# A change to a kernel

A Trainium2 kernel in Tile for eight cores. Each change is traced through the code before it is run; then its result is given, and at the end why.

## The inputs

From the reference program:

~~~python
kernel_name = 'mk_xattn_ffn_d2_seqx_r8_9f516b'
~~~

The reference program's inputs, by name, type and shape, before any split over the cores:

~~~text
x: bfloat16 [128, 64, 128]
ctx_1024: bfloat16 [128, 64, 128]
L0_ffn_w1: bfloat16 [512, 128]
L0_ffn_conv_w: bfloat16 [512, 1, 3]
L0_ffn_conv_b: bfloat16 [512]
L0_ffn_w2: bfloat16 [128, 512]
L1_ffn_w1: bfloat16 [512, 128]
L1_ffn_w2: bfloat16 [128, 512]
~~~

## The kernel

This version passes the check below. Parts that the changes do not touch are left out, as marked.

~~~python
import numpy as np
from concourse import mybir, bass
from concourse.libnrt import PhysicalAddress, get_dma_mask_from_physical as dma_mask, logical_to_physical_core_id as l2p
from concourse.kernels.custom_comms.operand import DstId, remote_transfer
BF = mybir.dt.bfloat16
F32 = mybir.dt.float32
F16 = mybir.dt.float16
ACT = mybir.ActivationFunctionType
ALU = mybir.AluOpType
AX = mybir.AxisListType
ENG = mybir.EngineType
B = 16
NT = 8
H = 512
MAGIC = 1536.0
AFLOOR = 1e-5 * 1e-5 ** 0.5
SAFE_SSQ = 225.0
PHASES = [("gelu_t", (0, 1, 2, 3)), ("silu", (0, 1, 2, 3)), ("exp", (0, 1, 2, 3)), ("gelu", (0, 1, 2, 3))]
BIAS = [[664, -1147, -2000, -2865], [0, -1000, -2000, -3000], [0, -1000, -2000, -3000], [0, -1000, -2219, -3000]]
FB, FT = 3000.0, 0.0
WARM = 0.65
MODE_NS = 300.0
FILL_FROM, FILL_WARM, FILL_TO, FILL_COLS = 700.0, 7200.0, 62000.0, 4200
LOAD_D, LOAD_A = 1.19, 0.94
def input_shard_spec():
    s = (("core_a", "core_b", "hbm"), None, None)
    return {"x": s, "ctx_1024": s}
def _tables():
    import ml_dtypes
    bf = ml_dtypes.bfloat16
    p = np.arange(128)
    t = (p % 64).astype(np.float64)
    d = np.arange(128)
    f = 1.0 / 10000.0 ** (2.0 * (d % 4) / 8.0)
    ang = t[:, None] * f[None, :]
    cos = np.cos(ang)
    sin = np.sin(ang) * np.where(d % 8 < 4, -1.0, 1.0)[None, :]
    ident = np.eye(128)
    slope = 2.0 ** (-(2 * np.arange(8)[None, :] + (p // 64)[:, None] + 1) / 2.0)
    w = np.exp(slope * ((p % 64)[:, None] - 63.0))[:, :, None] * ((p // 64)[:, None, None] == np.arange(2))
    w = np.repeat(w.reshape(128, 16), 8, axis=1)
    cst = np.concatenate([ident, cos, sin, w], axis=1).astype(np.float32).astype(bf)
    mask = (((p // 8) % 4)[:, None] == np.arange(4)[None, :]).astype(np.float32)
    slopes = 2.0 ** (-(np.arange(16) + 1) / 2.0)
    rel = np.arange(64)[None, :] - t[:, None]
    rows = np.concatenate([cos[:64, :8].reshape(-1), sin[:64, :8].reshape(-1), slopes, [np.e]])
    rows = np.concatenate([np.repeat(rows[None], 128, axis=0), rel, np.full((128, 1), -1.0)], axis=1).astype(np.float32)
    return cst, ident.astype(np.float16), mask, rows
class Op:
    __slots__ = ("i", "alts", "preds", "succs", "alloc", "frees", "prio", "start", "fin", "pick", "table", "left", "bias", "at", "feeds", "phase", "cols", "mode")
class Sched:
    LOAD = {"D": LOAD_D, "A": LOAD_A}
    LAT = {"D": 75, "A": 150, "P": 70, "T": 200, "X": 0, "O": 0}
    def __init__(self, units):
        self.ops, self.wr, self.rd = [], {}, {}
        self.units = {k: [(0.0, u) for u in v] for k, v in units.items()}
        self.holder = {}
    def add(self, alts, r=(), w=(), alloc=None, free=(), table=None, bias=0.0, at=0.0, g=None, cols=None, mode="n"):
        o = Op()
        if alts[0][0] == "T":
            o_cols = alts[0][1] / 0.833 if cols is None else cols
            alts = [("T", alts[0][1] * WARM, alts[0][2])]
        o.cols = o_cols if alts[0][0] == "T" else 0
        o.mode = mode
        o.i, o.alts, o.alloc, o.frees, o.table, o.bias, o.at = len(self.ops), alts, alloc, list(free), table, bias, at
        o.phase = None if table is None else next(i for i, p in enumerate(PHASES) if p[0] == table and g in p[1])
        o.preds, o.succs = set(), []
        for k in r:
            o.preds.update(self.wr.get(k, ()))
        for k in w:
            o.preds.update(self.wr.get(k, ()))
            o.preds.update(self.rd.get(k, ()))
        for k in r:
            self.rd.setdefault(k, []).append(o)
        for k in w:
            if k in r or not self.rd.get(k):
                self.wr.setdefault(k, []).append(o)
            else:
                self.wr[k] = [o]
            self.rd[k] = []
        o.preds.discard(o)
        self.ops.append(o)
        return o
    def lat(self, a, b):
        if a == b:
            return 127 if a == "D" else (100 if a == "A" else 0)
        return self.LAT[a] + (50 if b == "T" else 0)
# ... lines 88 to 166 left out
    def fillers(self, pe):
        out, done, end, last = [], [], FILL_FROM, None
# ... lines 169 to 198 left out
        return out
def dv(n, mode=1, ptr=0):
    return 62 + n / (0.96 * mode) + 67 * ptr
def ac(n, psum=True, ap=0):
    return (51 if psum else 93) + 0.833 * n + 93 * ap
def pl(n):
    return 340 + 0.62 * n
def kernel(tc, ins, outs):
    nc = tc.nc
    V, S, G, T = nc.vector, nc.scalar, nc.gpsimd, nc.tensor
    x, ctx, out = ins["x"], ins["ctx_1024"], outs[0]
    U, NG = 2, 4
    UD = U * 128
    cst_np, id16_np, mask_np, rows_np = _tables()
    with tc.sbuf_pool(name="sb", bufs=1) as sb, tc.psum_pool(name="ps", bufs=1) as ps:
        def st(shape, dt, name):
            return sb.tile(shape, dt, name=name)
        def gt(shape, dt, name):
            return [sb.tile(shape, dt, name=f"{name}{g}") for g in range(NG)]
        pa_ = [ps.tile([128, 512], F32, name=f"pa{i}") for i in range(3)]
        pb_ = [ps.tile([128, 512], F32, name=f"pb{i}") for i in range(4)]
        spare = ps.tile([128, 512], F32, name="spare")
        sch = Sched({"A": pa_, "B": pb_})
        add, unit = sch.add, sch.holder
        busy = st([128, 640], BF, "busy")
        sch.fill = lambda n, mode: T.matmul(spare[0:64 if mode == "v" else 128, 0:n], busy[:, 0:64 if mode == "v" else 128], busy[:, 128:128 + n],
                                            start=True, stop=True)
        xs = gt([128, U, 128], BF, "xs")
        ctk = st([128, NT, 128], BF, "ctk")
        cst = st([128, 512], BF, "cst")
        mask = st([128, 4], F32, "mask")
        id16 = st([128, 128], F16, "id16")
        wsrc = [ins["L0_ffn_w1"], ins["L0_ffn_w2"], ins["L1_ffn_w1"], ins["L1_ffn_w2"]]
        wt = [st([128, 512], BF, f"w{i}") for i in range(4)]
        cwB = st([128, 1536], BF, "cwB")
        cb = st([128, 512], BF, "cb")
        cbs = st([128, 512], BF, "cbs")
        cdup = st([128, B, 128], BF, "cdup")
        ident, cosT, sinT = cst[:, 0:128], cst[:, 128:256], cst[:, 256:384]
        w8 = cst[:, 384:512].rearrange("p (h e) -> p h e", e=8)
        def load_x(g):
            nc.sync.dma_start(out=xs[g][:], in_=x[g * 2 * U:(g + 1) * 2 * U].rearrange("(k b) i d -> (b i) k d", b=2))
        def load_w(i):
            src = wsrc[i][:].rearrange("(p c) d -> p (c d)", c=4) if i % 2 == 0 else wsrc[i][:]
            nc.sync.dma_start(out=wt[i][:], in_=src)
        def load_cdup():
            for h in range(2):
                nc.sync.dma_start(out=cdup[64 * h:64 * h + 64], in_=ctx[:].rearrange("b j d -> j b d"))
        def X(at, fn, key):
            add([("X", 0.001, fn)], w=[key], at=at)
        ld = nc.sync.dma_start
        X(2330, lambda: load_x(0), ("xs", 0))
        X(2660, lambda: ld(out=cst[:], in_=nc.inline_tensor(cst_np, name="cst_c")[:]), "cst")
        X(3080, lambda: load_x(1), ("xs", 1))
        X(4550, lambda: ld(out=ctk[:], in_=ctx[:].rearrange("(k b) i d -> (b i) k d", b=2)), "ctk")
        X(4950, lambda: load_w(0), ("wt", 0))
        X(5300, lambda: load_x(2), ("xs", 2))
        X(5650, lambda: load_x(3), ("xs", 3))
        X(5950, lambda: ld(out=id16[:], in_=nc.inline_tensor(id16_np, name="id16_c")[:]), "id16")
        X(6990, lambda: ld(out=cwB[:], in_=ins["L0_ffn_conv_w"][:].rearrange("o a k -> a (o k)").to_broadcast([128, 1536])), "cwB")
        X(7400, lambda: ld(out=cb[:], in_=ins["L0_ffn_conv_b"][:].rearrange("(a o) -> a o", a=1).to_broadcast([128, 512])), "cb")
        X(7770, lambda: load_w(1), ("wt", 1))
        X(7900, lambda: ld(out=mask[:], in_=nc.inline_tensor(mask_np, name="mask_c")[:]), "mask")
        X(8190, lambda: load_w(2), ("wt", 2))
        X(8590, lambda: load_w(3), ("wt", 3))
        X(11500, load_cdup, "cdup")
        rows_c = nc.inline_tensor(rows_np, name="rows_c")
        mhalf = st([128, U], F32, "mhalf")
        ones1 = st([128, 128], BF, "ones1")
        m1536 = st([128, 1], F32, "m1536")
        p1536 = st([128, 1], F32, "p1536")
        hBD = gt([128, U, 128], BF, "hBD")
        xqP = gt([128, 3, 2 * U, 64], BF, "xqP")
        VBD = st([128, B, 8, 18], BF, "VBD")
        onesf = st([128, 128], F32, "onesf")
        KBD = st([128, B, 4, 64], BF, "KBD")
        def small_consts():
            V.memset(mhalf[:], -0.5)
            V.memset(busy[:], 1.0)
            V.memset(ones1[:], 1.0)
            V.memset(m1536[:], -MAGIC)
            V.memset(p1536[:], MAGIC)
        def first_table():
            S.activation(warm[:], mhalf[:], ACT.Gelu_apprx_tanh)
        warm = st([128, U], F32, "warm")
        add([("D", 450, small_consts)], w=["mhalf", "ones1", "m1536"], bias=1e5)
        add([("A", 1500, first_table)], r=["mhalf"], w=["warm"], bias=2e5)
        for g in range(NG):
            add([("D", 200, lambda g=g: V.memset(hBD[g][:], 0.0))], w=[("hBD", g, 0), ("hBD", g, 1)], bias=9e4)
            def pads(g=g):
                V.memset(xqP[g][:, 0, :, 0:1], 0.0)
                V.memset(xqP[g][:, 2, :, 63:64], 0.0)
            add([("D", 130, pads)], w=[("pad", g)], bias=8e4)
        add([("P", 135, lambda: G.memset(onesf[:], 1.0))], w=["onesf"], bias=1e5)
        def P2(ap):
            return ap.rearrange("p a b -> p (a b)")
        def bfu(key):
            return unit[key][:].bitcast(BF)
        def hfu(key):
            return unit[key][:].bitcast(F16)
        def alt(dn, an, fd, fa):
            return [("D", dn, fd), ("A", an, fa)]
        ctT = st([128, NT, 128], BF, "ctT")
        for hf in range(2):
            def tr(hf=hf):
                for k in range(4):
                    T.transpose(bfu(("ctT", hf))[:, k * 128:(k + 1) * 128], ctk[:, hf * 4 + k, :], ident)
            add([("T", 428, tr)], r=["ctk", "cst"], w=[("pctT", hf)], alloc=("B", ("ctT", hf)))
            o = P2(ctT[:, hf * 4:hf * 4 + 4, :])
            add(alt(331, 478, lambda o=o, hf=hf: V.tensor_copy(out=o, in_=bfu(("ctT", hf))[:, 0:512]),
                    lambda o=o, hf=hf: S.copy(o, bfu(("ctT", hf))[:, 0:512])),
                r=[("pctT", hf)], w=[("ctT", hf)], free=[("ctT", hf)])
        def stats(src, sk, tag, g, bias, ic=None):
            stt = st([128, U, 6], F32, f"st_{tag}{g}")
            mv = st([128, U, 2], F32, f"mv_{tag}{g}")
# ... lines 314 to 322 left out
                add([("P", 182, lambda: G.tensor_scalar(out=ve[:], in0=mv[:, :, 1], scalar1=1e-5, scalar2=None, op0=ALU.add)),
                     ("D", 70, lambda: V.tensor_scalar(out=ve[:], in0=mv[:, :, 1], scalar1=1e-5, scalar2=None, op0=ALU.add))],
                    r=mvk, w=[("ve", tag, g)], bias=bias)
            else:
                add([("P", 345, lambda: G.tensor_scalar(out=ve[:], in0=mv[:, :, 1], scalar1=iv2[:, ic:ic + 1], scalar2=ev2[:, ic:ic + 1],
                                                        op0=ALU.mult, op1=ALU.add))],
                    r=mvk + [("iv2", ic), ("ev2", ic)], w=[("ve", tag, g)], bias=bias)
            add([("P", 345 + 160 * U, lambda: G.tensor_tensor(out=rs[:], in0=ve[:], in1=mhalf[:], op=ALU.pow))],
                r=[("ve", tag, g), "mhalf"], w=[("rs", tag, g)], bias=bias)
            return mv, rs, mvk
        xr1, xr2, xr3 = (gt([128, U, 128], F32, f"xr{i}_") for i in (1, 2, 3))
        mine = gt([128, U, 128], BF, "mine")
        for g in range(NG):
# ... lines 336 to 338 left out
            for k in range(U):
                add([("D", 223, lambda k=k, g=g, xn=xn, mv=mv, rs=rs: V.tensor_scalar(
                    out=xn[:, k, :], in0=xs[g][:, k, :], scalar1=mv[:, k, 0:1], scalar2=rs[:, k:k + 1],
                    op0=ALU.subtract, op1=ALU.mult))], r=[("xs", g), mvk[k], ("rs", "a", g)], w=[("xn", g, k)], bias=bi)
            def tr(g=g, xn=xn):
                for k in range(U):
                    T.transpose(bfu(("xnT", g))[:, k * 128:(k + 1) * 128], xn[:, k, :], ident)
            add([("T", 214, tr)], r=[("xn", g, k) for k in range(U)] + ["cst"], w=[("pxnT", g)], alloc=("B", ("xnT", g)), bias=bi)
            xnT = st([128, U, 128], BF, f"xnT1_{g}")
            add(alt(dv(UD, 2), ac(UD), lambda g=g, xnT=xnT: V.tensor_copy(out=P2(xnT[:]), in_=bfu(("xnT", g))[:, 0:UD]),
                    lambda g=g, xnT=xnT: S.copy(P2(xnT[:]), bfu(("xnT", g))[:, 0:UD])),
                r=[("pxnT", g)], w=[("xnT", g)], free=[("xnT", g)], bias=bi)
            def zmm(g=g, xnT=xnT):
                pz = unit[("z", g)]
                for k in range(U):
                    T.matmul(pz[:, k * 128:(k + 1) * 128], ctT[:, g * U + k, :], xnT[:, k, :], start=True, stop=True)
            add([("T", 240, zmm)], r=[("xnT", g), ("ctT", g // 2)], w=[("pz", g)], alloc=("B", ("z", g)), bias=bi)
            gz = st([128, U, 128], BF, f"gz{g}")
            add([("A", ac(UD), lambda g=g, gz=gz: S.activation(P2(gz[:]), unit[("z", g)][:, 0:UD], ACT.Gelu_apprx_tanh))],
                r=[("pz", g)], w=[("gz", g)], table="gelu_t", bias=bi, g=g)
            for b in range(2):
                def hm(b=b, g=g, gz=gz):
                    sl = slice(64 * b, 64 * b + 64)
                    V.tensor_tensor(out=hBD[g][sl, :, 64 * b:64 * b + 64], in0=gz[sl, :, sl],
                                    in1=unit[("z", g)][sl, 0:UD].rearrange("p (a b) -> p a b", a=U)[:, :, sl], op=ALU.mult)
                add([("D", dv(U * 64), hm)], r=[("gz", g), ("pz", g), ("hBD", g, b)], w=[("hBD", g, b)], free=[("z", g)], bias=bi)
            def ymm(g=g):
                for k in range(U):
                    T.matmul(unit[("y", g)][:, k * 128:(k + 1) * 128], hBD[g][:, k, :], ctk[:, g * U + k, :], start=True, stop=True)
            add([("T", 180, ymm)], r=[("hBD", g, 0), ("hBD", g, 1), "ctk"], w=[("py", g)], alloc=("B", ("y", g)), bias=bi)
            add([("D", dv(UD), lambda g=g: V.tensor_tensor(out=P2(xr1[g][:]), in0=unit[("y", g)][:, 0:UD], in1=P2(xs[g][:]), op=ALU.add))],
                r=[("py", g), ("xs", g)], w=[("xr1", g, k) for k in range(U)], free=[("y", g)], bias=bi)
        hqs, hTs = gt([128, U, 512], F16, "hq"), gt([128, U * 4, 128], BF, "hT")
        hids = [gt([128, 512], BF, f"hid{k}_") for k in range(U)]
        asum = st([128, 4], F32, "asum")
        mc, inv, iv2, ev2 = (st([128, 4], F32, n) for n in ("mc", "inv", "iv2", "ev2"))
        wT = [st([128, 4, 128], BF, f"wT{i}") for i in range(4)]
        Wk = st([128, 3, 512], BF, "Wk")
        for i in range(4):
            jk = hids[i % 2][2 + i // 2]
            add([("A", 613, lambda i=i, jk=jk: S.activation(jk[:], wt[i][:], ACT.Abs, accum_out=asum[:, i:i + 1]))],
                r=[("wt", i)], w=[("asum", i)])
        for ws in ((0,), (1,), (2, 3)):
            sl = slice(ws[0], ws[-1] + 1)
            add([("T", 216, lambda sl=sl, ws=ws: T.matmul(unit[("tot", ws)][:, 0:len(ws)], onesf[:], asum[:, sl], start=True, stop=True))],
                r=[("asum", i) for i in ws] + ["onesf"], w=[("ptot", ws)], alloc=("B", ("tot", ws)))
            add([("D", 70, lambda sl=sl, ws=ws: V.tensor_scalar(out=mc[:, sl], in0=unit[("tot", ws)][:, 0:len(ws)], scalar1=1.0 / 65536.0,
                                                               scalar2=1e-5, op0=ALU.mult, op1=ALU.max))],
                r=[("ptot", ws)], w=[("mc", i) for i in ws], free=[("tot", ws)])
            add([("D", 81, lambda sl=sl: V.reciprocal(out=inv[:, sl], in_=mc[:, sl]))], r=[("mc", ws[0])], w=[("inv", i) for i in ws])
            if ws[0] != 1:
                add([("P", 150, lambda sl=sl: G.tensor_tensor(out=iv2[:, sl], in0=inv[:, sl], in1=inv[:, sl], op=ALU.mult))],
                    r=[("inv", ws[0])], w=[("iv2", ws[0])])
                add([("P", 345, lambda sl=sl: G.tensor_scalar(out=ev2[:, sl], in0=iv2[:, sl], scalar1=1e-5, scalar2=0.0, op0=ALU.mult, op1=ALU.add))],
                    r=[("iv2", ws[0])], w=[("ev2", ws[0])])
            for i in ws:
                tr_ = tq = st([128, 512], F16, f"tr{i}")
                def rnd(eng, i=i, tr_=tr_):
                    eng.tensor_scalar(out=tr_[:], in0=wt[i][:], scalar1=inv[:, i:i + 1], scalar2=MAGIC, op0=ALU.mult, op1=ALU.add)
                add([("D", 263, lambda rnd=rnd: rnd(V)), ("P", 659, lambda rnd=rnd: rnd(G))], r=[("wt", i), ("inv", i)], w=[("trd", i)])
                add([("D", 197, lambda tq=tq, tr_=tr_: V.tensor_scalar(out=tq[:], in0=tr_[:], scalar1=MAGIC + 1, scalar2=MAGIC - 1,
                                                                    op0=ALU.min, op1=ALU.max))], r=[("trd", i)], w=[("tt", i)])
                def tr(i=i, t=tq):
                    tv = t[:].rearrange("p (c d) -> p c d", c=4) if i % 2 == 0 else t[:].rearrange("p (o c) -> p c o", c=4)
                    for c in range(4):
                        T.transpose(hfu(("wT", i))[:, c * 128:(c + 1) * 128], tv[:, c, :], id16[:])
                add([("T", 428, tr)], r=[("tt", i), "id16"], w=[("pwT", i)], alloc=("B", ("wT", i)))
                sg = -1.0 if i % 2 == 0 else 1.0
                add(alt(331, 571, lambda i=i, sg=sg: V.tensor_scalar(out=P2(wT[i][:]), in0=hfu(("wT", i))[:, 0:512], scalar1=-MAGIC, scalar2=sg,
                                                                    op0=ALU.add, op1=ALU.mult),
                        lambda i=i, sg=sg: S.activation(P2(wT[i][:]), hfu(("wT", i))[:, 0:512], ACT.Identity,
                                                        bias=(m1536 if sg > 0 else p1536)[:], scale=sg)),
                    r=[("pwT", i), "m1536"], w=[("wT", i)], free=[("wT", i)])
                if i == 0:
                    cwv = cwB[:].rearrange("q (p c k) -> q k c p", c=4, k=3)
                    for k in range(3):
                        def wk(eng, k=k):
                            eng.tensor_tensor(out=Wk[:, k, :].rearrange("q (c p) -> q c p", c=4), in0=wT[0][:], in1=cwv[:, k], op=ALU.mult)
                        add([("D", 602, lambda wk=wk: wk(V)), ("P", 1342, lambda wk=wk: wk(G))],
                            r=[("wT", 0), "cwB"], w=[("Wk", k)])
        add([("P", 660, lambda: G.tensor_scalar(out=cbs[:].rearrange("a (c p) -> a c p", c=4), in0=cb[:].rearrange("a (p c) -> a c p", c=4),
                                                  scalar1=1.0 / 128.0, scalar2=0.0, op0=ALU.mult, op1=ALU.add))], r=["cb"], w=["cbs"])
        def in_quant(g, xin, sk, tag, ic, bi):
            mv, rs, mvk = stats(xin, sk, tag, g, bi, ic)
# ... lines 423 to 425 left out
            for k in range(U):
                add([("A", 293, lambda k=k: S.activation(c[:, k, :], xin[:, k, :], ACT.Identity, bias=mv[:, k, 0:1], scale=-1.0)),
                     ("P", 421, lambda k=k: G.tensor_scalar(out=c[:, k, :], in0=xin[:, k, :], scalar1=-1.0, scalar2=mv[:, k, 0:1],
                                                            op0=ALU.mult, op1=ALU.add))],
                    r=[mvk[k], sk(k)], w=[("c", tag, g, k)], bias=bi)
            ck = [("c", tag, g, k) for k in range(U)]
            add([("D", dv(UD), lambda: V.tensor_reduce(out=a[:], in_=c[:], axis=AX.X, op=ALU.max, apply_absolute_value=True))],
                r=ck, w=[("a", tag, g)], bias=bi)
            add([("D", 70, lambda: V.tensor_scalar(out=e[:], in0=a[:], scalar1=AFLOOR, scalar2=1.0 / 127.0, op0=ALU.max, op1=ALU.mult))],
                r=[("a", tag, g)], w=[("e", tag, g)], bias=bi)
            add([("D", 81, lambda: V.reciprocal(out=s[:], in_=e[:]))], r=[("e", tag, g)], w=[("s", tag, g)], bias=bi)
            for k in range(U):
                def quant(eng, k=k):
                    eng.tensor_scalar(out=u[:, k, :], in0=c[:, k, :], scalar1=s[:, k:k + 1], scalar2=MAGIC, op0=ALU.mult, op1=ALU.add)
                add([("D", 198, lambda quant=quant: quant(V)), ("P", 421, lambda quant=quant: quant(G))],
                    r=[ck[k], ("s", tag, g)], w=[("u", tag, g, k)], bias=bi)
            add([("P", 150, lambda: G.tensor_tensor(out=em[:], in0=e[:], in1=rs[:], op=ALU.mult))],
                r=[("e", tag, g), ("rs", tag, g)], w=[("em", tag, g)], bias=bi)
            return u, em
        def ffn_tail(g, hid, hk, xin, sk, xout, ok, ic, tag, bi):
            a, dq, r, dm = (st([128, U], F32, f"{n}_{tag}{g}") for n in ("ha", "hd", "hr", "hdm"))
            hq, hT = hqs[g], hTs[g]
            for k in range(U):
                add([("D", dv(512), lambda k=k: V.tensor_reduce(out=a[:, k:k + 1], in_=hid[k][:], axis=AX.X, op=ALU.max,
                                                                apply_absolute_value=True))],
                    r=[hk(k)], w=[("ha", tag, g, k)], bias=bi)
            hak = [("ha", tag, g, k) for k in range(U)]
            add([("D", 70, lambda: V.tensor_scalar(out=dq[:], in0=a[:], scalar1=1e-5, scalar2=1.0 / 127.0, op0=ALU.max, op1=ALU.mult))],
                r=hak, w=[("hd", tag, g)], bias=bi)
            add([("D", 81, lambda: V.reciprocal(out=r[:], in_=dq[:]))], r=[("hd", tag, g)], w=[("hr", tag, g)], bias=bi)
            add([("P", 345, lambda: G.tensor_scalar(out=dm[:], in0=dq[:], scalar1=mc[:, ic:ic + 1], scalar2=0.0, op0=ALU.mult, op1=ALU.add)),
                 ("D", 130, lambda: V.tensor_scalar(out=dm[:], in0=dq[:], scalar1=mc[:, ic:ic + 1], scalar2=None, op0=ALU.mult))],
                r=[("hd", tag, g), ("mc", ic)], w=[("hdm", tag, g)], bias=bi)
            for k in range(U):
                def q(eng, k=k):
                    eng.tensor_scalar(out=hq[:, k, :], in0=hid[k][:], scalar1=r[:, k:k + 1], scalar2=MAGIC, op0=ALU.mult, op1=ALU.add)
                add([("P", 659, lambda q=q: q(G)), ("D", 264, lambda q=q: q(V))], r=[hk(k), ("hr", tag, g)], w=[("hq", tag, g, k)], bias=bi)
                uk = ("hT", tag, g, k)
                def tr(k=k, uk=uk):
                    for c in range(4):
                        T.transpose(hfu(uk)[:, c * 128:(c + 1) * 128], hq[:, k, c * 128:(c + 1) * 128], id16[:])
                add([("T", 428, tr)], r=[("hq", tag, g, k), "id16"], w=[("phT", tag, g, k)], alloc=("B", uk), bias=bi)
                o = P2(hT[:, k * 4:k * 4 + 4, :])
                add(alt(331, 571, lambda o=o, uk=uk: V.tensor_scalar(out=o, in0=hfu(uk)[:, 0:512], scalar1=-MAGIC, scalar2=None, op0=ALU.add),
                        lambda o=o, uk=uk: S.activation(o, hfu(uk)[:, 0:512], ACT.Identity, bias=m1536[:])),
                    r=[("phT", tag, g, k), "m1536"], w=[uk], free=[uk], bias=bi)
                pk = ("po", tag, g, k)
                def mm(k=k, pk=pk):
                    for c in range(4):
                        T.matmul(unit[pk][:, 0:128], hT[:, k * 4 + c, :], wT[ic][:, c, :], start=(c == 0), stop=(c == 3))
                add([("T", 450, mm)], r=[uk, ("wT", ic)], w=[("ppo", tag, g, k)], alloc=("B", pk), bias=bi)
                add([("D", 263, lambda k=k, pk=pk: V.scalar_tensor_tensor(out=xout[:, k, :], in0=unit[pk][:, 0:128], scalar=dm[:, k:k + 1],
                                                                          in1=xin[:, k, :], op0=ALU.mult, op1=ALU.add))],
                    r=[("ppo", tag, g, k), sk(k), ("hdm", tag, g)], w=[ok(k)], free=[pk], bias=bi)
        for g in range(NG):
            bi = BIAS[1][g]
            sk = lambda k, g=g: ("xr1", g, k)
            u, em = in_quant(g, xr1[g], sk, "b", 0, bi)
            v = st([128, U, 128], BF, f"v2_{g}")
            for k in range(U):
                def deq(eng, k=k, u=u, v=v, em=em):
                    eng.tensor_scalar(out=v[:, k, :], in0=u[:, k, :], scalar1=-MAGIC, scalar2=em[:, k:k + 1], op0=ALU.add, op1=ALU.mult)
                add([("D", 163, lambda deq=deq: deq(V)), ("P", 700, lambda deq=deq: deq(G))],
                    r=[("u", "b", g, k), ("em", "b", g)], w=[("v", g, k)], bias=bi)
            def tr(g=g, v=v):
                for k in range(U):
                    T.transpose(bfu(("vT", g))[:, k * 128:(k + 1) * 128], v[:, k, :], ident)
            add([("T", 214, tr)], r=[("v", g, k) for k in range(U)] + ["cst"], w=[("pvT", g)], alloc=("B", ("vT", g)), bias=bi)
            def ctr(eng, g=g):
                o = xqP[g][:, 1].rearrange("p b i -> p (b i)")
                eng(o, bfu(("vT", g))[:, 0:UD])
            add(alt(dv(UD, 2), ac(UD), lambda ctr=ctr: ctr(lambda o, i: V.tensor_copy(out=o, in_=i)), lambda ctr=ctr: ctr(S.copy)),
                r=[("pvT", g)], w=[("xq", g, 1)], free=[("vT", g)], bias=bi)
            add([("D", 130, lambda g=g: V.tensor_copy(out=xqP[g][:, 0, :, 1:64], in_=xqP[g][:, 1, :, 0:63])),
                 ("P", 330, lambda g=g: G.tensor_copy(out=xqP[g][:, 0, :, 1:64], in_=xqP[g][:, 1, :, 0:63]))],
                r=[("xq", g, 1), ("pad", g)], w=[("xq", g, 0)], bias=bi)
            add([("D", 130, lambda g=g: V.tensor_copy(out=xqP[g][:, 2, :, 0:63], in_=xqP[g][:, 1, :, 1:64])),
                 ("P", 330, lambda g=g: G.tensor_copy(out=xqP[g][:, 2, :, 0:63], in_=xqP[g][:, 1, :, 1:64]))],
                r=[("xq", g, 1), ("pad", g)], w=[("xq", g, 2)], bias=bi)
            hid = []
            for k in range(U):
                hd = hids[k][g]
                hid.append(hd)
                pk = ("ph", "b", g, k)
                def mm(g=g, k=k, pk=pk):
                    for n, s_ in enumerate((1, 0, 2)):
                        T.matmul(unit[pk][:], xqP[g][:, s_, 2 * k:2 * k + 2, :], Wk[:, s_, :], start=(n == 0), stop=False)
                    T.matmul(unit[pk][:], ones1[:], cbs[:], start=False, stop=True)
                add([("T", 1708, mm)], r=[("xq", g, i) for i in range(3)] + [("Wk", i) for i in range(3)] + ["cbs", "ones1"],
                    w=[pk], alloc=("A", pk), bias=bi)
                add([("A", 478, lambda hd=hd, pk=pk: S.activation(hd[:], unit[pk][:], ACT.Silu))], r=[pk], w=[("hid", "b", g, k)],
                    free=[pk], table="silu", bias=bi, g=g)
            ffn_tail(g, hid, lambda k, g=g: ("hid", "b", g, k), xr1[g], sk, xr2[g], lambda k, g=g: ("xr2", g, k), 1, "b", bi)
        kc = st([128, NT, 128], BF, "kc")
        ks = st([128, NT, 128], BF, "ks")
        def rot(eng, o, i, n, r):
            ov = o.rearrange("p k (h r f) -> p (k h) r f", r=2, f=4)
            iv = i.rearrange("p k (h r f) -> p (k h) r f", r=2, f=4)
            sv = sinT.rearrange("p (h r f) -> p h r f", r=2, f=4)
            eng.tensor_tensor(out=ov[:, :, r, :], in0=iv[:, :, 1 - r, :], in1=sv[:, 0:1, r, :].to_broadcast([128, n * 16, 4]), op=ALU.mult)
        KT = st([128, NT * 128], BF, "KT")
        for hf in range(2):
            sl = slice(hf * 4, hf * 4 + 4)
            add([("P", 1050, lambda sl=sl: G.tensor_tensor(out=kc[:, sl], in0=ctk[:, sl], in1=cosT.unsqueeze(1).to_broadcast([128, 4, 128]), op=ALU.mult))],
                r=["ctk", "cst"], w=[("kc", hf)])
            for r in range(2):
                add([("P", 600, lambda sl=sl, r=r: rot(G, ks[:, sl], ctk[:, sl], 4, r))], r=["ctk", "cst"], w=[("ks", hf, r)])
            def mm(hf=hf):
                pk = unit[("KT", hf)]
                for k in range(4):
                    T.matmul(pk[:, k * 128:(k + 1) * 128], kc[:, hf * 4 + k, :], ident, start=True, stop=False)
                    T.matmul(pk[:, k * 128:(k + 1) * 128], ks[:, hf * 4 + k, :], ident, start=False, stop=True)
            add([("T", 856, mm)], r=[("kc", hf), ("ks", hf, 0), ("ks", hf, 1), "cst"], w=[("pKT", hf)], alloc=("B", ("KT", hf)))
            add([("A", 478, lambda hf=hf: S.copy(KT[:, hf * 512:(hf + 1) * 512], unit[("KT", hf)][:]))], r=[("pKT", hf)], w=[("KT", hf)],
                free=[("KT", hf)])
            for h in range(4):
                bs = slice(hf * 8, hf * 8 + 8)
                ki = KT[:, hf * 512:(hf + 1) * 512].rearrange("p (b j) -> p b j", j=64)
                add([("P", 659, lambda h=h, bs=bs, ki=ki: G.tensor_scalar(out=KBD[:, bs, h, :], in0=ki, scalar1=mask[:, h:h + 1], scalar2=0.0,
                                                                         op0=ALU.mult, op1=ALU.add)),
                     ("A", 613, lambda h=h, bs=bs, ki=ki: S.activation(KBD[:, bs, h, :], ki, ACT.Copy, scale=mask[:, h:h + 1]))],
                    r=[("KT", hf), "mask"], w=[("KBD", hf, h)])
        for h in range(2):
            bs = slice(8 * h, 8 * h + 8)
            vo = VBD[:, bs].rearrange("p b hp (a e) -> p b (hp a) e", e=9)
            add([("P", 2000, lambda bs=bs, vo=vo: G.tensor_tensor(
                out=vo[:, :, :, 0:8], in0=cdup[:, bs].rearrange("p b (h e) -> p b h e", e=8),
                in1=w8.unsqueeze(1).to_broadcast([128, 8, 16, 8]), op=ALU.mult))], r=["cdup", "cst"], w=[("VBD", h, 0)])
            add([("P", 250, lambda vo=vo: G.tensor_copy(out=vo[:, :, :, 8], in_=w8[:, :, 0].unsqueeze(1).to_broadcast([128, 8, 16])))],
                r=["cst"], w=[("VBD", h, 1)])
        vk = [("VBD", h, i) for h in range(2) for i in range(2)]
        ssq = st([128, 1], F32, "ssq")
        big = st([128, 1], F32, "big")
        flag = st([128, 1], mybir.dt.int32, "flag")
        kv = st([128, 64, 128], BF, "kv")
        sqj = kv[:, 0:NT, :].rearrange("p a b -> p (a b)")
        slow = []
        add([("A", 1040, lambda: S.activation(sqj, P2(ctk[:]), ACT.Square, accum_out=ssq[:]))], r=["ctk"], w=["ssq"], bias=FB)
        add([("D", 65, lambda: V.tensor_scalar(out=big[:], in0=ssq[:], scalar1=SAFE_SSQ, scalar2=None, op0=ALU.is_gt))],
            r=["ssq"], w=["big"], bias=FB)
        add([("T", 220, lambda: T.matmul(unit["flag"][:, 0:1], onesf[:], big[:], start=True, stop=True))],
            r=["big", "onesf"], w=["pflag"], alloc=("B", "flag"), bias=FB)
        add([("D", 65, lambda: V.tensor_copy(out=flag[:], in_=unit["flag"][:, 0:1]))], r=["pflag"], w=["flag"], free=["flag"], bias=FB)
        add([("P", 200, lambda: slow.append(nc.values_load(flag[0:1, 0:1], engines=[ENG.Pool, ENG.SP], min_val=0, max_val=128,
                                                           skip_runtime_bounds_check_because="only compared with 0")))],
            r=["flag"], w=["slow"], at=FT, bias=FB)
        xt = st([128, 1106], F32, "xt")
        xS = st([128, U * 16, 64], F32, "xS")
        x1 = st([128, 4096], F32, "x1")
        xq, xl = st([128, U, 128], F32, "xq"), st([128, U * 16], F32, "xl")
        def exact(g, qc, qs, att):
            cs = [xt[:, n * 512:(n + 1) * 512].rearrange("p (j r f) -> p j r f", r=2, f=4) for n in range(2)]
            TT = G.tensor_tensor
            def load(k):
                for b in range(2):
                    nc.sync.dma_start(out=kv[64 * b:64 * b + 64].rearrange("p j d -> p (j d)"),
                                      in_=ctx[(g * U + k) * 2 + b:(g * U + k) * 2 + b + 1].rearrange("o j d -> o (j d)").to_broadcast([64, 8192]))
            def halves(v, n, out):
                while n:
                    TT(out=v[..., 0:n] if n > 1 else out, in0=v[..., 0:n], in1=v[..., n:2 * n], op=ALU.add)
                    n //= 2
# ... lines 587 to 631 left out
        for g in range(NG):
# ... lines 633 to 636 left out
            add([("D", 131, lambda mv=mv, rs=rs, nmr=nmr: V.scalar_tensor_tensor(out=nmr[:], in0=mv[:, :, 0], scalar=-1.0, in1=rs[:],
                                                                              op0=ALU.mult, op1=ALU.mult))],
                r=mvk + [("rs", "c", g)], w=[("nmr", g)], bias=bi)
# ... lines 640 to 643 left out
                     ("P", 421, lambda k=k, g=g, n3=n3, rs=rs, nmr=nmr: G.tensor_scalar(
                         out=n3[:, k, :], in0=xr2[g][:, k, :], scalar1=rs[:, k:k + 1], scalar2=nmr[:, k:k + 1], op0=ALU.mult, op1=ALU.add))],
                    r=[sk(k), ("rs", "c", g), ("nmr", g)], w=[("n3", g, k)], bias=bi)
            n3k = [("n3", g, k) for k in range(U)]
            def cosq(eng, qc=qc, n3=n3):
                eng.tensor_tensor(out=qc[:], in0=n3[:], in1=cosT.unsqueeze(1).to_broadcast([128, U, 128]), op=ALU.mult)
            add([("D", dv(UD, 2), lambda cosq=cosq: cosq(V)), ("P", 590, lambda cosq=cosq: cosq(G))], r=n3k + ["cst"], w=[("qc", g)], bias=bi)
            for r in range(2):
                add([("D", 135, lambda r=r, qs=qs, n3=n3: rot(V, qs[:], n3[:], U, r)),
                     ("P", 360, lambda r=r, qs=qs, n3=n3: rot(G, qs[:], n3[:], U, r))], r=n3k + ["cst"], w=[("qs", g, r)], bias=bi)
            def mm(g=g, qc=qc, qs=qs):
                pq = unit[("q", g)]
                for k in range(U):
                    T.matmul(pq[:, k * 128:(k + 1) * 128], qc[:, k, :], ident, start=True, stop=False)
                    T.matmul(pq[:, k * 128:(k + 1) * 128], qs[:, k, :], ident, start=False, stop=True)
# ... lines 659 to 661 left out
            PT = st([128, 4, 512], BF, f"PT{g}")
# ... lines 663 to 665 left out
            for q in range(4):
                pk = ("sc", g, q)
                def mm(g=g, q=q, pk=pk, QT=QT):
                    rw = slice(32 * q, 32 * q + 32)
                    n = 0
                    for k in range(2):
                        for b in range(2):
                            for pr in range(2):
                                T.matmul(unit[pk][:, n * 64:(n + 1) * 64], KBD[rw, (g * U + k) * 2 + b, 2 * pr:2 * pr + 2, :],
                                         QT[rw, k, 64 * b:64 * b + 64], start=True, stop=True, tile_position=(32 * q, 0))
                                n += 1
# ... lines 677 to 679 left out
                def pv(g=g, q=q, PT=PT):
                    po = unit[("pv", g)]
                    for k in range(2):
                        for b in range(2):
                            for pr in range(2):
                                hp = 2 * q + pr
                                n = (k * 2 + b) * 2 + pr
                                T.matmul(po[64 * b:64 * b + 64, k * 144 + hp * 18:k * 144 + hp * 18 + 18],
                                         PT[:, q, n * 64:(n + 1) * 64], VBD[:, (g * U + k) * 2 + b, hp, :], start=True, stop=True)
# ... lines 689 to 692 left out
            def ov(g=g):
                return unit[("pv", g)][:, 0:288].rearrange("p (h e) -> p h e", e=9)
            add([("D", 265, lambda ov=ov, rec=rec: V.reciprocal(out=rec[:], in_=ov()[:, :, 8]))], r=ppk, w=[("rec", g)], free=[pov], bias=bi)
            add([("D", dv(UD), lambda ov=ov, rec=rec, att=att: V.tensor_tensor(
                out=att[:].rearrange("p k (h e) -> p (k h) e", e=8), in0=ov()[:, :, 0:8],
                in1=rec[:].unsqueeze(2).to_broadcast([128, 32, 8]), op=ALU.mult))], r=ppk + [("rec", g)], w=[("att", g)], free=[pov], bias=bi)
            add([("P", 480, lambda g=g, qc=qc, qs=qs, att=att: exact(g, qc, qs, att))], r=[("att", g), "slow", ("qc", g)] + [("qs", g, r) for r in range(2)],
                w=[("att", g)], bias=bi)
            add([("P", 679, lambda g=g, att=att: G.tensor_tensor(out=xr3[g][:], in0=att[:], in1=xr2[g][:], op=ALU.add)),
                 ("D", dv(UD), lambda g=g, att=att: V.tensor_tensor(out=xr3[g][:], in0=att[:], in1=xr2[g][:], op=ALU.add))],
                r=[("att", g)] + [sk(k) for k in range(U)], w=[("xr3", g, k) for k in range(U)], bias=bi)
# ... lines 704 to 707 left out
            def tr(g=g, u=u):
                for k in range(U):
                    T.transpose(hfu(("uT", g))[:, k * 128:(k + 1) * 128], u[:, k, :], id16[:])
# ... lines 711 to 726 left out
        every = [nc.dram_tensor(f"every{g}", (7, U, 128, 128), BF) for g in range(NG)]
# ... lines 728 to 736 left out
                    def phys(q):
                        return l2p(base + q, arm.node_id_4, trn_type="TRN2")
# ... lines 739 to 762 left out
~~~

## The check

Each version is built for the chip and then run in the instruction-level simulator with its race detector on. The run must end, and the outputs must be finite and agree with the reference within bounds. A version can fail by a data race, a semaphore race, a deadlock, NaN or inf, wrong values, a read of memory that it has not written, or a refusal by the build. The simulator fills memory that was never written with NaN and refuses most reads of bytes that still belong to an earlier tile. Tile gives a tile its slot at its first write; tiles of one tag take their slots in the order in which the code first writes them, while other ready work may be reordered; a deadlock over slots is found when the kernel is built. The race detector takes semaphore waits and drains, with what follows from them, as order. Queue order serves between TensorE's matmuls and transposes, except in the row-tile case below; on another engine it does not order a compute instruction's write after an earlier compute instruction's read, whatever the distance. It also counts as data races, when nothing orders them, two engines on one PSUM bank and 32-partition quadrant, reads included; two matmuls from different row tiles of one tiling mode into one bank and quadrant; and two Pool instructions in which different Q7 cores both read or both write the same 16 partitions, the cores being counted from each operand's start partition. A wait on an engine's compute instruction covers its earlier compute instructions. Most reads of SBUF or PSUM bytes last written under another tensor's name are refused, padding included.

## Change 1, to the kernel above

~~~diff
--- before.py
+++ after.py
@@ -38,9 +38,10 @@
     ident = np.eye(128)
     slope = 2.0 ** (-(2 * np.arange(8)[None, :] + (p // 64)[:, None] + 1) / 2.0)
     w = np.exp(slope * ((p % 64)[:, None] - 63.0))[:, :, None] * ((p // 64)[:, None, None] == np.arange(2))
-    w = np.repeat(w.reshape(128, 16), 8, axis=1)
-    cst = np.concatenate([ident, cos, sin, w], axis=1).astype(np.float32).astype(bf)
-    mask = (((p // 8) % 4)[:, None] == np.arange(4)[None, :]).astype(np.float32)
+    w = w.reshape(128, 16).astype(np.float32).astype(bf).astype(np.float64)
+    cst = np.concatenate([ident, cos, sin], axis=1).astype(np.float32).astype(bf)
+    mask = (((p // 8) % 4)[:, None] == np.arange(4)[None, :])
+    mask = np.concatenate([mask, w], axis=1).astype(np.float32)
     slopes = 2.0 ** (-(np.arange(16) + 1) / 2.0)
     rel = np.arange(64)[None, :] - t[:, None]
     rows = np.concatenate([cos[:64, :8].reshape(-1), sin[:64, :8].reshape(-1), slopes, [np.e]])
@@ -225,8 +226,8 @@
                                             start=True, stop=True)
         xs = gt([128, U, 128], BF, "xs")
         ctk = st([128, NT, 128], BF, "ctk")
-        cst = st([128, 512], BF, "cst")
-        mask = st([128, 4], F32, "mask")
+        cst = st([128, 384], BF, "cst")
+        mask = st([128, 20], F32, "mask")
         id16 = st([128, 128], F16, "id16")
         wsrc = [ins["L0_ffn_w1"], ins["L0_ffn_w2"], ins["L1_ffn_w1"], ins["L1_ffn_w2"]]
         wt = [st([128, 512], BF, f"w{i}") for i in range(4)]
@@ -235,7 +236,6 @@
         cbs = st([128, 512], BF, "cbs")
         cdup = st([128, B, 128], BF, "cdup")
         ident, cosT, sinT = cst[:, 0:128], cst[:, 128:256], cst[:, 256:384]
-        w8 = cst[:, 384:512].rearrange("p (h e) -> p h e", e=8)
         def load_x(g):
             nc.sync.dma_start(out=xs[g][:], in_=x[g * 2 * U:(g + 1) * 2 * U].rearrange("(k b) i d -> (b i) k d", b=2))
         def load_w(i):
@@ -268,7 +268,7 @@
         m1536 = st([128, 1], F32, "m1536")
         p1536 = st([128, 1], F32, "p1536")
         hBD = gt([128, U, 128], BF, "hBD")
-        xqP = gt([128, 3, 2 * U, 64], BF, "xqP")
+        xqP = gt([128, 2 * U, 66], BF, "xqP")
         VBD = st([128, B, 8, 18], BF, "VBD")
         onesf = st([128, 128], F32, "onesf")
         KBD = st([128, B, 4, 64], BF, "KBD")
@@ -286,8 +286,8 @@
         for g in range(NG):
             add([("D", 200, lambda g=g: V.memset(hBD[g][:], 0.0))], w=[("hBD", g, 0), ("hBD", g, 1)], bias=9e4)
             def pads(g=g):
-                V.memset(xqP[g][:, 0, :, 0:1], 0.0)
-                V.memset(xqP[g][:, 2, :, 63:64], 0.0)
+                V.memset(xqP[g][:, :, 0:1], 0.0)
+                V.memset(xqP[g][:, :, 65:66], 0.0)
             add([("D", 130, pads)], w=[("pad", g)], bias=8e4)
         add([("P", 135, lambda: G.memset(onesf[:], 1.0))], w=["onesf"], bias=1e5)
         def P2(ap):
@@ -364,10 +364,12 @@
                 add([("D", dv(U * 64), hm)], r=[("gz", g), ("pz", g), ("hBD", g, b)], w=[("hBD", g, b)], free=[("z", g)], bias=bi)
             def ymm(g=g):
                 for k in range(U):
-                    T.matmul(unit[("y", g)][:, k * 128:(k + 1) * 128], hBD[g][:, k, :], ctk[:, g * U + k, :], start=True, stop=True)
-            add([("T", 180, ymm)], r=[("hBD", g, 0), ("hBD", g, 1), "ctk"], w=[("py", g)], alloc=("B", ("y", g)), bias=bi)
-            add([("D", dv(UD), lambda g=g: V.tensor_tensor(out=P2(xr1[g][:]), in0=unit[("y", g)][:, 0:UD], in1=P2(xs[g][:]), op=ALU.add))],
-                r=[("py", g), ("xs", g)], w=[("xr1", g, k) for k in range(U)], free=[("y", g)], bias=bi)
+                    T.matmul(unit[("y", g)][:, k * 128:(k + 1) * 128], ident, xs[g][:, k, :], start=True, stop=False)
+                    T.matmul(unit[("y", g)][:, k * 128:(k + 1) * 128], hBD[g][:, k, :], ctk[:, g * U + k, :], start=False, stop=True)
+            add([("T", 400, ymm)], r=[("hBD", g, 0), ("hBD", g, 1), "ctk", "cst", ("xs", g)], w=[("py", g)], alloc=("B", ("y", g)), bias=bi)
+            add(alt(dv(UD), ac(UD), lambda g=g: V.tensor_copy(out=P2(xr1[g][:]), in_=unit[("y", g)][:, 0:UD]),
+                    lambda g=g: S.copy(P2(xr1[g][:]), unit[("y", g)][:, 0:UD])),
+                r=[("py", g)], w=[("xr1", g, k) for k in range(U)], free=[("y", g)], bias=bi)
         hqs, hTs = gt([128, U, 512], F16, "hq"), gt([128, U * 4, 128], BF, "hT")
         hids = [gt([128, 512], BF, f"hid{k}_") for k in range(U)]
         asum = st([128, 4], F32, "asum")
@@ -437,8 +439,9 @@
             for k in range(U):
                 def quant(eng, k=k):
                     eng.tensor_scalar(out=u[:, k, :], in0=c[:, k, :], scalar1=s[:, k:k + 1], scalar2=MAGIC, op0=ALU.mult, op1=ALU.add)
-                add([("D", 198, lambda quant=quant: quant(V)), ("P", 421, lambda quant=quant: quant(G))],
-                    r=[ck[k], ("s", tag, g)], w=[("u", tag, g, k)], bias=bi)
+                add([("D", 198, lambda quant=quant: quant(V)), ("P", 421, lambda quant=quant: quant(G)),
+                     ("A", 387, lambda k=k: S.activation(u[:, k, :], c[:, k, :], ACT.Identity, scale=s[:, k:k + 1], bias=p1536[:]))],
+                    r=["m1536", ck[k], ("s", tag, g)], w=[("u", tag, g, k)], bias=bi)
             add([("P", 150, lambda: G.tensor_tensor(out=em[:], in0=e[:], in1=rs[:], op=ALU.mult))],
                 r=[("e", tag, g), ("rs", tag, g)], w=[("em", tag, g)], bias=bi)
             return u, em
@@ -459,7 +462,9 @@
             for k in range(U):
                 def q(eng, k=k):
                     eng.tensor_scalar(out=hq[:, k, :], in0=hid[k][:], scalar1=r[:, k:k + 1], scalar2=MAGIC, op0=ALU.mult, op1=ALU.add)
-                add([("P", 659, lambda q=q: q(G)), ("D", 264, lambda q=q: q(V))], r=[hk(k), ("hr", tag, g)], w=[("hq", tag, g, k)], bias=bi)
+                add([("P", 659, lambda q=q: q(G)), ("D", 264, lambda q=q: q(V)),
+                     ("A", 706, lambda k=k: S.activation(hq[:, k, :], hid[k][:], ACT.Identity, scale=r[:, k:k + 1], bias=p1536[:]))],
+                    r=["m1536", hk(k), ("hr", tag, g)], w=[("hq", tag, g, k)], bias=bi)
                 uk = ("hT", tag, g, k)
                 def tr(k=k, uk=uk):
                     for c in range(4):
@@ -492,16 +497,9 @@
                     T.transpose(bfu(("vT", g))[:, k * 128:(k + 1) * 128], v[:, k, :], ident)
             add([("T", 214, tr)], r=[("v", g, k) for k in range(U)] + ["cst"], w=[("pvT", g)], alloc=("B", ("vT", g)), bias=bi)
             def ctr(eng, g=g):
-                o = xqP[g][:, 1].rearrange("p b i -> p (b i)")
-                eng(o, bfu(("vT", g))[:, 0:UD])
+                eng(xqP[g][:, :, 1:65], bfu(("vT", g))[:, 0:UD].rearrange("p (b i) -> p b i", i=64))
             add(alt(dv(UD, 2), ac(UD), lambda ctr=ctr: ctr(lambda o, i: V.tensor_copy(out=o, in_=i)), lambda ctr=ctr: ctr(S.copy)),
-                r=[("pvT", g)], w=[("xq", g, 1)], free=[("vT", g)], bias=bi)
-            add([("D", 130, lambda g=g: V.tensor_copy(out=xqP[g][:, 0, :, 1:64], in_=xqP[g][:, 1, :, 0:63])),
-                 ("P", 330, lambda g=g: G.tensor_copy(out=xqP[g][:, 0, :, 1:64], in_=xqP[g][:, 1, :, 0:63]))],
-                r=[("xq", g, 1), ("pad", g)], w=[("xq", g, 0)], bias=bi)
-            add([("D", 130, lambda g=g: V.tensor_copy(out=xqP[g][:, 2, :, 0:63], in_=xqP[g][:, 1, :, 1:64])),
-                 ("P", 330, lambda g=g: G.tensor_copy(out=xqP[g][:, 2, :, 0:63], in_=xqP[g][:, 1, :, 1:64]))],
-                r=[("xq", g, 1), ("pad", g)], w=[("xq", g, 2)], bias=bi)
+                r=[("pvT", g), ("pad", g)], w=[("xq", g)], free=[("vT", g)], bias=bi)
             hid = []
             for k in range(U):
                 hd = hids[k][g]
@@ -509,9 +507,9 @@
                 pk = ("ph", "b", g, k)
                 def mm(g=g, k=k, pk=pk):
                     for n, s_ in enumerate((1, 0, 2)):
-                        T.matmul(unit[pk][:], xqP[g][:, s_, 2 * k:2 * k + 2, :], Wk[:, s_, :], start=(n == 0), stop=False)
+                        T.matmul(unit[pk][:], xqP[g][:, 2 * k:2 * k + 2, s_:s_ + 64], Wk[:, s_, :], start=(n == 0), stop=False)
                     T.matmul(unit[pk][:], ones1[:], cbs[:], start=False, stop=True)
-                add([("T", 1708, mm)], r=[("xq", g, i) for i in range(3)] + [("Wk", i) for i in range(3)] + ["cbs", "ones1"],
+                add([("T", 1708, mm)], r=[("xq", g)] + [("Wk", i) for i in range(3)] + ["cbs", "ones1"],
                     w=[pk], alloc=("A", pk), bias=bi)
                 add([("A", 478, lambda hd=hd, pk=pk: S.activation(hd[:], unit[pk][:], ACT.Silu))], r=[pk], w=[("hid", "b", g, k)],
                     free=[pk], table="silu", bias=bi, g=g)
@@ -528,8 +526,11 @@
             sl = slice(hf * 4, hf * 4 + 4)
             add([("P", 1050, lambda sl=sl: G.tensor_tensor(out=kc[:, sl], in0=ctk[:, sl], in1=cosT.unsqueeze(1).to_broadcast([128, 4, 128]), op=ALU.mult))],
                 r=["ctk", "cst"], w=[("kc", hf)])
+            sch.ops[-1].alts.append(("D", 329, lambda sl=sl: V.tensor_tensor(
+                out=kc[:, sl], in0=ctk[:, sl], in1=cosT.unsqueeze(1).to_broadcast([128, 4, 128]), op=ALU.mult)))
             for r in range(2):
-                add([("P", 600, lambda sl=sl, r=r: rot(G, ks[:, sl], ctk[:, sl], 4, r))], r=["ctk", "cst"], w=[("ks", hf, r)])
+                add([("P", 600, lambda sl=sl, r=r: rot(G, ks[:, sl], ctk[:, sl], 4, r)),
+                     ("D", 200, lambda sl=sl, r=r: rot(V, ks[:, sl], ctk[:, sl], 4, r))], r=["ctk", "cst"], w=[("ks", hf, r)])
             def mm(hf=hf):
                 pk = unit[("KT", hf)]
                 for k in range(4):
@@ -543,17 +544,22 @@
                 ki = KT[:, hf * 512:(hf + 1) * 512].rearrange("p (b j) -> p b j", j=64)
                 add([("P", 659, lambda h=h, bs=bs, ki=ki: G.tensor_scalar(out=KBD[:, bs, h, :], in0=ki, scalar1=mask[:, h:h + 1], scalar2=0.0,
                                                                          op0=ALU.mult, op1=ALU.add)),
+                     ("D", 263, lambda h=h, bs=bs, ki=ki: V.tensor_scalar(out=KBD[:, bs, h, :], in0=ki, scalar1=mask[:, h:h + 1], scalar2=None,
+                                                                          op0=ALU.mult)),
                      ("A", 613, lambda h=h, bs=bs, ki=ki: S.activation(KBD[:, bs, h, :], ki, ACT.Copy, scale=mask[:, h:h + 1]))],
                     r=[("KT", hf), "mask"], w=[("KBD", hf, h)])
-        for h in range(2):
-            bs = slice(8 * h, 8 * h + 8)
-            vo = VBD[:, bs].rearrange("p b hp (a e) -> p b (hp a) e", e=9)
-            add([("P", 2000, lambda bs=bs, vo=vo: G.tensor_tensor(
-                out=vo[:, :, :, 0:8], in0=cdup[:, bs].rearrange("p b (h e) -> p b h e", e=8),
-                in1=w8.unsqueeze(1).to_broadcast([128, 8, 16, 8]), op=ALU.mult))], r=["cdup", "cst"], w=[("VBD", h, 0)])
-            add([("P", 250, lambda vo=vo: G.tensor_copy(out=vo[:, :, :, 8], in_=w8[:, :, 0].unsqueeze(1).to_broadcast([128, 8, 16])))],
-                r=["cst"], w=[("VBD", h, 1)])
-        vk = [("VBD", h, i) for h in range(2) for i in range(2)]
+        for h in range(16):
+            vo = VBD[:, :, h // 2, 9 * (h % 2):9 * (h % 2) + 9]
+            vi = cdup[:, :, 8 * h:8 * h + 8]
+            add([("A", 293, lambda vo=vo, vi=vi, h=h: S.activation(vo[:, :, 0:8], vi, ACT.Copy, scale=mask[:, 4 + h:5 + h])),
+                 ("P", 421, lambda vo=vo, vi=vi, h=h: G.tensor_scalar(out=vo[:, :, 0:8], in0=vi, scalar1=mask[:, 4 + h:5 + h], scalar2=0.0,
+                                                                    op0=ALU.mult, op1=ALU.add)),
+                 ("D", 163, lambda vo=vo, vi=vi, h=h: V.tensor_scalar(out=vo[:, :, 0:8], in0=vi, scalar1=mask[:, 4 + h:5 + h], scalar2=None,
+                                                                    op0=ALU.mult))], r=["cdup", "mask"], w=[("VBD", h)])
+        add([("P", 565, lambda: G.tensor_copy(out=VBD[:].rearrange("p b hp (a e) -> p b (hp a) e", e=9)[:, :, :, 8],
+                                              in_=mask[:, 4:20].unsqueeze(1).to_broadcast([128, 16, 16])))],
+            r=["mask"], w=[("VBD", 16)])
+        vk = [("VBD", h) for h in range(17)]
         ssq = st([128, 1], F32, "ssq")
         big = st([128, 1], F32, "big")
         flag = st([128, 1], mybir.dt.int32, "flag")
~~~

### Trace

**Step 1: the hunks.**
- `_tables`: `w` stays `[128,16]`, is rounded through bf16 and moves from `cst` to `mask`.
- Tiles: `cst` `[128,384]` BF, `mask` `[128,20]` F32; `w8` is removed.
- `xqP[g]`: `[128,3,4,64]` becomes `[128,4,66]`; the pad memsets move to columns 0 and 65.
- `ymm`: an identity matmul adds `xs` inside PSUM unit `("y",g)`; the evacuation becomes a copy on D or A.
- `quant` and `q`: an A alternative with `bias=p1536`, and a read of key `"m1536"`.
- `ctr` and the conv `mm`: one padded copy, windows `s_:s_+64`; both shift copies are removed.
- `kc`, `ks`, `KBD`: D alternatives.
- `VBD`: 16 per-head scalings and one copy of the ninth columns; `vk` has 17 keys.

**Step 2: table widths and values.**
`cst_np` concatenates ident, cos and sin: 3*128 = 384, the new tile width. The slices `0:128`, `128:256` and `256:384` cover it. `mask` is 4 + 16 = 20 columns, and `ld(out=mask[:], ...)` fills all 20.

`w` before the reshape is `[128,8,2]`, so column 2*hp + a holds head 2hp+a, non-zero only where a = p//64. The old table repeated each column eight times in bf16; the new one holds the same bf16-rounded number in fp32. Values are unchanged.

Does any line still use `w8`? The two printed uses are both replaced. `exact` is partly left out; its printed part takes its tables from `xt`, whose 1106 columns are 512+512+16+1+64+1 from `rows`. No unseen use is assumed.

**Step 3: conv windows.**
`ctr` writes `xqP[g][:, :, 1:65]`, shape [128,4,64], from `[:,0:256]` viewed as (4,64). So padded[b][j+1] = x[b][j], while padded[b][0] and padded[b][65] are memset to zero for all four b.

- `s_`=1: columns 1..64, element i is x[i]; formerly plane 1.
- `s_`=0: columns 0..63, element 0 is 0 and element i is x[i-1]; the old plane 0 was `[...,1:64]` from `[...,0:63]` with pad 0. Equal.
- `s_`=2: columns 2..65, element i is x[i+1] and element 63 is 0; the old plane 2. Equal.

For k=0, b is 0 and 1; for k=1, b is 2 and 3. Every byte read is written before the read: key `("xq",g)` is written by `ctr`, which reads `("pad",g)`, so the pads are also emitted earlier. Tile supplies the waits from the accesses.

**Step 4: is the strided stationary operand legal?**
`xqP[g][:, 2*k:2*k+2, s_:s_+64]` is partitions 128, then step 66 count 2, then step 1 count 64. It can no longer be merged into one run of 128. The Trainium skill's SBUF page takes the partitions from dim 0 and lets later dims be element steps along the partition; both are such steps here and stay within the row of 264. A bf16 operand starting at an odd element is at a multiple of its 2 bytes, which that page accepts. The column count remains 128 and the output `[128,512]` is one bank. The printed lines hold no rule against it, but this is the newest operand form in the diff.

**Step 5: accumulation in `ymm`.**
For k=0: `ident` with `start=True, stop=False` on columns 0:128 gives ident.T @ xs = xs, set by the first matmul. Then hBD with `start=False` adds on the same columns. For k=1: `start=True` on columns 128:256 of the same bank.

Does that second start destroy group 0? The PSUM page says that `first_mm` clears only bits over the bank, not data. Group k=0 has already finished its last add, and TensorE writes land in issue order, so nothing accumulates onto 0:128 afterwards. The sum survives.

`ident` is in `cst` and the op reads `"cst"` and `("xs",g)`, so both loads precede it. bf16 times one is exact in fp32. The evacuation reads 256 fp32 columns into `xr1[g]`, also 256 fp32. The old add had the same result up to rounding. V or S reads the bank after the group; Tile orders same-bank pairs within the tensor.

**Step 6: ScalarE quantisation.**
`S.activation(u[:,k,:], c[:,k,:], Identity, scale=s[:,k:k+1], bias=p1536[:])` computes c*s + 1536 in fp32 and rounds on output. `u` is transposed through `hfu` with `id16`, so it is F16, where values 1409..1663 have spacing 1. Integer rounding happens on the output as before. The fused affine has one rounding instead of two; that changes only near-ties.

Is `p1536` written? `small_consts` memsets it in the op that carries key `"m1536"`, and the new reads name that key. `r` in `ffn_tail` is the reciprocal tile, not rebound, and `hid` is the parameter of that call. `hq` is `hqs[g]`, F16 `[128,2,512]`; shapes match `hid[k]` `[128,512]`. A wrong table set is not a concern by the ScalarE page: cheap functions such as identity and copy are in every set.

**Step 7: the D alternatives.**
`kc` on V: inputs [128,4,128] bf16 with a broadcast `cosT`, all starting at partition 0, so no quadrant mismatch. `sch.ops[-1].alts.append` acts on the op just added; it is a P op, so its list was kept by `add` unchanged. `rot(V,...)` has the form already given for `qs`. `KBD` on V multiplies by a `[128,1]` fp32 scalar from `mask`; output and input are [128,8,64]. None touches PSUM.

**Step 8: `VBD`.**
h=0: `VBD[:, :, 0, 0:9]`, first eight from `cdup[:, :, 0:8]`, scalar `mask[:,4:5]`. h=7: hp 3, columns 9:18, `cdup[:, :, 56:64]`, scalar column 11. h=15: hp 7, columns 9:18, `cdup[:, :, 120:128]`, scalar column 19, the last one.

Each is [128,16,8] on both sides. The ninth column: `(hp a)` merges as 18 = 2*9, giving [128,16,16] at step 9, filled from `mask[:,4:20]` broadcast over b; entry 2hp+a equals w of that head. The fp32 to bf16 cast is exact after the pre-rounding.

Do different engines write one byte twice? Heads own columns 9a..9a+7, the copy owns 9a+8: disjoint. All 18 columns of all 8 pairs are written, so pv's `VBD[:, b, hp, :]` finds no unwritten byte. Pool operands all start at partition 0, so each Q7 core keeps its own 16 partitions. The G forms read no PSUM.

**Step 9: removed order and space.**
The removed shift copies had no other reader than the conv matmul. `xqP` shrinks from 1536 to 528 bytes per g and `cst` by 256; `mask` grows by 64. PSUM units are unchanged: `("y",g)` is still allocated by `ymm` and freed by its single reader. The scheduler's selection code is left out; it receives more alternatives of the same form.

**Step 10: weighing.**
No step leads to a failure. The riskiest new access is the window `xqP[g][:, 2*k:2*k+2, s_:s_+64]`, closed by the pad memsets of columns 0 and 65 with the `ctr` write of 1:65, and by `r=[("pvT", g), ("pad", g)]`. The residual risk is a builder limit on the two-dim stationary operand, or a use of `w8` in omitted code. The forecast is a pass.

Verdict before the run: it passes the check (chance of passing: 85 in 100).

### Result

The version was refused by the build.

~~~text
AssertionError: matmul: the stationary operand (lhsT) lowers to [[264, 128], [66, 2], [1, 64]], which must be a [K, M] pattern with exactly one free dimension (got 3 dims including the partition dim); slice or rearrange lhsT so its free dims merge (the compiler back end: "RHS AP can only have one free dimension")
~~~

## Trying a fix

The build refuses the conv matmul's stationary operand `xqP[g][:, 2 * k:2 * k + 2, s_:s_ + 64]`. In the new `[128, 2 * U, 66]` tile a partition row holds 4*66 = 264 elements, hence [264, 128]; the two sequences lie 66 apart, hence [66, 2]; each window is [1, 64]. They would merge only if 66 were 64, as in the old planes. Step 4 counted both steps as legal, but a stationary operand takes one free dimension. A repair has to supply one-dimensional windows and keep the rows in order (b i). Restoring planes would bring the shift copies back, and interleaving the sequences would permute the output rows. One 64-column matmul per sequence, into its own 64 output partitions, keeps the padded tile. No other printed lhsT has this form.

~~~diff
--- before.py
+++ after.py
@@ -507,7 +507,9 @@
                 pk = ("ph", "b", g, k)
                 def mm(g=g, k=k, pk=pk):
-                    for n, s_ in enumerate((1, 0, 2)):
-                        T.matmul(unit[pk][:], xqP[g][:, 2 * k:2 * k + 2, s_:s_ + 64], Wk[:, s_, :], start=(n == 0), stop=False)
-                    T.matmul(unit[pk][:], ones1[:], cbs[:], start=False, stop=True)
+                    for b in range(2):
+                        po = unit[pk][64 * b:64 * b + 64, :]
+                        for n, s_ in enumerate((1, 0, 2)):
+                            T.matmul(po, xqP[g][:, 2 * k + b, s_:s_ + 64], Wk[:, s_, :], start=(n == 0), stop=False)
+                        T.matmul(po, ones1[:, 0:64], cbs[:], start=False, stop=True)
                 add([("T", 1708, mm)], r=[("xq", g)] + [("Wk", i) for i in range(3)] + ["cbs", "ones1"],
                     w=[pk], alloc=("A", pk), bias=bi)
~~~

Each lhsT is now [128, 64] with one free dimension, and `pv` already writes partitions 64*b to 64*b+64 in the same way. Each half closes its group before the next starts, in its own two quadrants and in one row tile, so sums and queue order hold. The matmuls rise from 4 to 8 while the cost 1708 stays, which affects only the planned order. A use of `w8` in omitted code or another hidden builder limit remains possible. Chance of passing: 84 in 100.

The patched version passed the check.

The run confirms that one free dimension per window cures the fault and that no second one stood behind it; it was not made on a chip. The change stays whole; given up is the full-width conv matmul, 8 of 64 columns for 4 of 128. The forecast that the kept 1708 "affects only the planned order" guesses at left-out lines: the printed `o_cols = alts[0][1] / 0.833` takes it too. A cost for 8 would go there.

## Why change 1 failed

The deciding rule comes from the builder's message: whatever later dims the memory lets an operand have, those of the stationary one must merge into a single free dimension. All three shifts share the same steps, so even the centre window was refused. Before the change the operand was `xqP[g][:, s_, 2 * k:2 * k + 2, :]`, whose blocks of 64 lay end to end; the shift copies bought that form.

On a chip. The build refuses this version, so no program exists and nothing reaches a chip.

The trace in hindsight. Step 4 went wrong. It wrote the pattern down correctly, then accepted it from the SBUF page's account of later dims as element steps along the partition. That account is about which partition an operand reaches; it does not grant TensorE's stationary operand more than one free dim. The step also rested on "The printed lines hold no rule against it", which closes a suspicion on the absence of a rule.

The printed code gave a warning: the lhsT slices in the first kernel's printed matmuls all reduce to one free dimension, such as `hBD[g][:, k, :]` and `KBD[rw, (g * U + k) * 2 + b, 2 * pr:2 * pr + 2, :]`, where 64-wide blocks lie 64 apart. The `pv` matmuls also showed the form that the patched version uses, 64 columns into 64 output partitions.

Step 10 did name the operand as the riskiest access and listed "a builder limit on the two-dim stationary operand", which is what struck. But it closed the access by who writes the bytes, which is a different question, and its sentence "No step leads to a failure" was false.

To carry over. When a change replaces shifted copies by windows into a padded tile, write out the [step, count] pairs of each matmul's stationary operand: its free dims must merge into one, so a row padded to 66 around windows of 64 is refused when one operand spans two rows.
